# A change to a kernel

A Trainium2 kernel in Tile for eight cores. Each change is traced through the code before it is run; then its result is given, and at the end why.

## The inputs

From the reference program:

~~~python
kernel_name = 'mk_conv_preact_d2_conv_nchw32_4fd965'
def setup_float32(seed: int = 0):
    np.random.seed(seed)
    _w = jnp.asarray
    def _rec_inputs():
        import jax
        import jax.numpy as jnp
        _gk = jax.random.key(0)
        x = -0.00033 + 1 * jax.random.normal(jax.random.fold_in(_gk, 1), (8, 32, 252, 252), jnp.float32)
        return x
    x = _rec_inputs()
    def _L0_conv_setup():
        import jax, jax.numpy as jnp
        import numpy as np
        key = jax.random.key(0)
        k1, k2 = jax.random.split(key)
        x = jax.random.normal(k1, (8, 32, 252, 252), dtype=jnp.float32)
        weight = jax.random.normal(k2, (32, 32, 5, 5), dtype=jnp.float32)
        return {'x': x, 'weight': weight}
    _L0_conv_all = _L0_conv_setup()
    _L0_conv_in = {k: v for k, v in _L0_conv_all.items() if k in ('weight', )}
    del _L0_conv_all
    def _L1_conv_setup():
        import jax, jax.numpy as jnp
        import numpy as np
        key = jax.random.key(0)
        k1, k2 = jax.random.split(key)
        x = jax.random.normal(k1, (8, 32, 252, 252), dtype=jnp.float32)
        weight = jax.random.normal(k2, (32, 32, 5, 5), dtype=jnp.float32)
        return {'x': x, 'weight': weight}
    _L1_conv_all = _L1_conv_setup()
    _L1_conv_in = {k: v for k, v in _L1_conv_all.items() if k in ('weight', )}
    del _L1_conv_all
    return {
        "x": x,
        "L0_conv_weight": _L0_conv_in["weight"],
        "L1_conv_weight": _L1_conv_in["weight"],
    }
def setup_inputs():
    return {k: jnp.asarray(v).astype(jnp.bfloat16) for k, v in setup_float32(0).items()}
~~~

## The kernel

This version passes the check below.

~~~python
import numpy as np
import concourse.bass as bass
import concourse.tile as tile
from concourse import mybir
from concourse.libnrt import (
    PhysicalAddress,
    get_dma_mask_from_physical,
    logical_to_physical_core_id,
)
BF = mybir.dt.bfloat16
F32 = mybir.dt.float32
ALU = mybir.AluOpType
ACTF = mybir.ActivationFunctionType
GROUPS = [list(range(8))]
NIMG, C, H, W = 8, 32, 252, 252
EPS = 1e-5
TAPS = (0, 1, 2, 4, 3)
def input_shard_spec():
    return {}
def _tables():
    selm = np.zeros((8, 128, 2, 3, 16), np.float32)
    for k in range(8):
        for layer, off in ((0, -2), (1, -1)):
            for s in range(4):
                for c in range(32):
                    p = s * 32 + c
                    selm[k, p, layer, 0, c // 2] = 1.0
                    selm[k, p, layer, 1, c // 2] = -1.0 if 32 * k + off + s < 0 else 0.0
                    selm[k, p, layer, 2, c // 2] = 1.0 if 32 * k + off + 28 + s < H else 0.0
    sel2 = np.zeros((128, 16), np.float32)
    for p in range(128):
        sel2[p, (p % 32) // 2] = 1.0 / (2 * H * W)
    eq = np.zeros((2, 2, 128), np.float32)
    eq[0, 0] = 1.0
    eq[1, 1] = 1.0
    ident = np.tile(np.eye(32, dtype=np.float32), (1, 4))
    idm = np.zeros((128, 4, 128), np.float32)
    for o in range(32):
        for r in range(4):
            for s in range(4):
                a = 1.0 if s == r + 1 else 0.0
                b = 1.0 if (s == 0 and r == 3) else 0.0
                for m, v in enumerate((a, (a + b) / 2, (a - b) / 2, b)):
                    idm[s * 32 + o, m, r * 32 + o] = v
    core = np.zeros((8, 128, 2), np.int32)
    core[0, :, 0] = 1
    core[7, :, 1] = 1
    return selm, sel2, eq, ident, idm, core
def kernel(tc, ins, outs):
    nc = tc.nc
    x, w0, w1 = ins["x"], ins["L0_conv_weight"], ins["L1_conv_weight"]
    out = outs[0]
    Pool, SP = mybir.EngineType.Pool, mybir.EngineType.SP
    selm_np, sel2_np, eq_np, ident_np, idm_np, core_np = _tables()
    d_selm = nc.inline_tensor(selm_np.reshape(8, 128, 96))
    d_sel2 = nc.inline_tensor(sel2_np)
    d_eq = nc.inline_tensor(eq_np)
    d_ident = nc.inline_tensor(ident_np)
    d_idm = nc.inline_tensor(idm_np)
    d_core = nc.inline_tensor(core_np)
    from contextlib import ExitStack
    with ExitStack() as es:
        cst = es.enter_context(tc.sbuf_pool(name="cst", bufs=1))
        tp = es.enter_context(tc.sbuf_pool(name="tp", bufs=2))
        vp = es.enter_context(tc.sbuf_pool(name="vp", bufs=2))
        wp = es.enter_context(tc.sbuf_pool(name="wp", bufs=3))
        ep = es.enter_context(tc.sbuf_pool(name="ep", bufs=2))
        jp = es.enter_context(tc.sbuf_pool(name="jp", bufs=1))
        op = es.enter_context(tc.sbuf_pool(name="op", bufs=2))
        sp = es.enter_context(tc.sbuf_pool(name="sp", bufs=3))
        rb = es.enter_context(tc.sbuf_pool(name="rb", bufs=2))
        ps = es.enter_context(tc.psum_pool(name="ps", bufs=6))
        ps2 = es.enter_context(tc.psum_pool(name="ps2", bufs=2))
        dr = es.enter_context(tc.tile_pool(name="dr", bufs=3, space=bass.MemoryType.DRAM))
        es.enter_context(tc.manual_schedule())
        wraw = cst.tile([32, 2, 800], BF, name="wraw")
        ident_f = cst.tile([32, 128], F32, name="ident_f")
        idm_f = cst.tile([128, 4, 128], F32, name="idm_f")
        sel2 = cst.tile([128, 1, 16], F32, name="sel2")
        eq = cst.tile([2, 2, 128], F32, name="eq")
        selm = cst.tile([128, 2, 3, 16], F32, name="selm")
        corem = cst.tile([128, 2], mybir.dt.int32, name="corem")
        warm = cst.tile([128, 1], F32, name="warm")
        nc.vector.memset(warm[:], 1.0)
        nc.scalar.dma_start(out=ident_f[:], in_=d_ident[:, :])
        nc.scalar.dma_start(out=wraw[:, 0, :], in_=w0[:, :, :, :].rearrange("o i a b -> o (i a b)"))
        nc.scalar.activation(warm[:], warm[:], ACTF.Sqrt)
        xt = cst.tile([128, NIMG, 10, 256], BF, name="xt")
        regs = {}
        def on(eng):
            if eng.engine not in regs:
                pid = eng.partition_id()
                regs[eng.engine] = (pid, eng.snap(pid * 32), eng.snap(pid // 7), eng.snap((7 - pid) // 7))
            return regs[eng.engine]
        xf = x[:, :, :, :].rearrange("b c h w -> b c (h w)")
        def load_interior(b, s, eng):
            k32 = on(eng)[1]
            sh = 4 if s == 3 else 0
            src = xf[b, :, bass.ds((k32 + 2) * W + (sh - 1), 24 * W)].rearrange("c (j f) -> c j f", f=4 * W)
            o = s * W - sh
            eng.dma_start(out=xt[32 * s : 32 * s + 32, b, 1:7, :], in_=src[:, :, o : o + 256])
        core0 = {(0, 0): 2, (0, 1): 1}
        core7 = {(7, 2): 250, (7, 3): 249, (8, 0): 2, (8, 1): 1, (8, 2): 2, (8, 3): 3, (9, 0): 4, (9, 1): 5, (9, 2): 6, (9, 3): 7}
        def load_edge(b0, b1, j, s, eng):
            _, k32, e7, e0 = on(eng)
            base = 4 * j + s - 2
            full = (j, s) in ((0, 2), (7, 1))
            m, d = (252, 0) if full else (250, 1)
            row = k32 + (base - d + 2 * m)
            if (j, s) in core0:
                row = row + e0 * (core0[(j, s)] - base)
            if (j, s) in core7:
                row = row + e7 * (core7[(j, s)] - base - 224)
            row = row % m + d
            p = slice(32 * s, 32 * s + 32)
            if full:
                eng.dma_start(out=xt[p, b0:b1, j, 1:253], in_=x[b0:b1, :, bass.ds(row, 1), :].rearrange("b c o w -> c (b o) w"))
            else:
                eng.dma_start(out=xt[p, b0:b1, j, :], in_=xf[b0:b1, :, bass.ds(row * W - 1, 256)].rearrange("b c w -> c b w"))
        for s in range(4):
            load_interior(0, s, nc.scalar)
        for j in (0, 7):
            for s in range(4):
                load_edge(0, 2, j, s, nc.scalar if s == 3 else nc.sync)
        nc.gpsimd.dma_start(out=idm_f[:], in_=d_idm[:, :, :])
        nc.gpsimd.dma_start(out=sel2[:, 0, :], in_=d_sel2[:, :])
        nc.gpsimd.dma_start(out=eq[:], in_=d_eq[:, :, :])
        pid = on(nc.sync)[0]
        nc.sync.dma_start(out=selm[:].rearrange("p a b c -> p (a b c)"), in_=d_selm[bass.ds(pid, 1), :, :].rearrange("o p f -> (o p) f"))
        for j in (8, 9):
            for s in range(4):
                load_edge(0, 2, j, s, nc.sync)
        for s in range(4):
            load_interior(1, s, nc.scalar)
        nc.scalar.dma_start(out=wraw[:, 1, :], in_=w1[:, :, :, :].rearrange("o i a b -> o (i a b)"))
        nc.sync.dma_start(out=corem[:], in_=d_core[bass.ds(pid, 1), :, :].rearrange("o p f -> (o p) f"))
        for s in range(4):
            load_interior(2, s, nc.sync)
        for j in (0, 7, 8, 9):
            for s in range(4):
                load_edge(2, NIMG, j, s, nc.sync)
        for b in range(3, NIMG):
            for s in range(4):
                load_interior(b, s, nc.sync)
        ident = cst.tile([32, 128], BF, name="ident")
        nc.vector.tensor_copy(ident[:], ident_f[:])
        idm = cst.tile([128, 4, 128], BF, name="idm")
        nc.vector.tensor_copy(idm[:], idm_f[:])
        m16 = cst.tile([128, 2, 128], mybir.dt.int32, name="m16")
        nc.gpsimd.memset(m16[:], 0)
        for q in range(2):
            nc.vector.tensor_scalar(m16[:, q, :], m16[:, q, :], corem[:, q : q + 1], None, ALU.add)
        wb = cst.tile([128, 2, 4, 640], BF, name="wb")
        nc.gpsimd.memset(wb[:, :, 0, :], 0.0)
        nc.gpsimd.memset(wb[:, :, 3, :], 0.0)
        for l in range(2):
            wv = wraw[:, l, :].rearrange("o (i t) -> o i t", t=25)
            ta = ps.tile([128, 512], F32, name="strm")
            tb = ps.tile([128, 512], F32, name="strm")
            for t in range(25):
                src = wv[:, :, (t % 5) * 5 + TAPS[t // 5]]
                dst = ta[0:32, t * 32 : t * 32 + 32] if t < 15 else tb[0:32, (t - 15) * 32 : (t - 15) * 32 + 32]
                nc.tensor.matmul(dst, lhsT=src, rhs=ident[:, 0:32], start=True, stop=True)
            wt = cst.tile([32, 800], BF, name=f"wt{l}")
            nc.vector.tensor_copy(wt[:, 0:480], ta[0:32, 0:480])
            nc.scalar.copy(wt[:, 480:800], tb[0:32, 0:320])
            tc_ = ps.tile([128, 512], F32, name="strm")
            td = ps.tile([128, 512], F32, name="strm")
            nc.tensor.matmul(tc_[:, 0:480], lhsT=ident[:], rhs=wt[:, 0:480], start=True, stop=True)
            nc.tensor.matmul(td[:, 0:320], lhsT=ident[:], rhs=wt[:, 480:800], start=True, stop=True)
            wl = cst.tile([128, 5, 160], BF, name=f"wl{l}")
            nc.vector.tensor_copy(wl[:, 0:3, :], tc_[:, 0:480].rearrange("p (b f) -> p b f", b=3))
            nc.scalar.copy(wl[:, 3:5, :], td[:, 0:320].rearrange("p (b f) -> p b f", b=2))
            for s in range(4):
                p = slice(32 * s, 32 * s + 32)
                na = (s + 1) * 32
                nb = (4 - s) * 32
                wbA = wb[p, l, 0, :].rearrange("p (b f) -> p b f", b=5)
                wbB = wb[p, l, 3, :].rearrange("p (b f) -> p b f", b=5)
                nc.vector.tensor_copy(wbA[:, :, 0:na], wl[p, :, 160 - na : 160])
                nc.vector.tensor_copy(wbB[:, :, 128 - nb : 128], wl[p, :, 0:nb])
            nc.vector.tensor_tensor(wb[:, l, 1, :], wb[:, l, 0, :], wb[:, l, 3, :], ALU.add)
            nc.vector.tensor_tensor(wb[:, l, 2, :], wb[:, l, 0, :], wb[:, l, 3, :], ALU.subtract)
            nc.vector.tensor_scalar(wb[:, l, 1:3, :], wb[:, l, 1:3, :], 0.5, None, ALU.mult)
        def halo(eng, v):
            eng.tensor_copy(v[:, :, 0:1], v[:, :, 2:3])
            eng.tensor_copy(v[:, :, 253:254], v[:, :, 251:252])
            eng.tensor_copy(v[:, :, 254:255], v[:, :, 250:251])
            eng.tensor_copy(v[:, :, 255:256], v[:, :, 3:4])
        stt = cst.tile([128, 2, NIMG, 6, 2], F32, name="stt")
        nc.vector.memset(stt[:], 0.0)
        def square(v, j0, j1, acc):
            junk = jp.tile([128, 7, 252], BF, name="junk")
            nc.scalar.activation(junk[:, 0 : j1 - j0, :], v[:, j0:j1, 1:253], ACTF.Square, accum_out=acc)
        def total(v, j0, j1, acc, eng="act"):
            if eng == "act":
                junk = jp.tile([128, 7, 252], BF, name="junk")
                nc.scalar.activation(junk[:, 0 : j1 - j0, :], v[:, j0:j1, 1:253], ACTF.Copy, accum_out=acc)
            else:
                junk = jp.tile([128, 7, 252], BF, name="junk2")
                nc.vector.tensor_scalar(junk[:, 0 : j1 - j0, :], v[:, j0:j1, 1:253], 1.0, 0.0, ALU.mult, ALU.add, accum_out=acc)
        XREG = ((0, 0), (1, 1), (2, 2))
        YREG = ((0, 0), (1, 0), (2, 0), (3, 0), (4, 2), (5, 1))
        def xstats_part(b, n, eng="act"):
            j0, j1 = ((0, 7), (0, 1), (7, 8))[n]
            square(xt[:, b], j0, j1, stt[:, 0, b, n, 1:2])
            total(xt[:, b], j0, j1, stt[:, 0, b, n, 0:1], eng)
        def send(*which):
            pst = ps2.tile([128, 128], F32, name="pst")
            for q in range(2):
                l, b = which[min(q, len(which) - 1)]
                reg = YREG if l else XREG
                for n, (pair, region) in enumerate(reg):
                    nc.tensor.matmul(
                        pst[0:2, q * 16 : q * 16 + 16],
                        lhsT=stt[:, l, b, pair, :],
                        rhs=selm[:, l, region, :],
                        start=(n == 0),
                        stop=(n == len(reg) - 1),
                    )
            mine = sp.tile([2, 32], F32, name="mine")
            nc.scalar.copy(mine[:], pst[0:2, 0:32])
            every = sp.tile([2, 8, 32], F32, name="every")
            with tc.collective(replica_groups=GROUPS, shared_outs=[every[:]], sems=1, stream="stat") as cc:
                n = cc.remote_dma_broadcast_einops(every[:], mine[:], remote_sem=cc.sems[0], repeat="R p f -> S p R f")
                cc.wait_inc(cc.sems[0], n, acquire=[every[:]])
            return every
        def receive_a(every):
            tot = sp.tile([2, 32], F32, name="tot")
            nc.vector.tensor_reduce(tot[:], every[:].rearrange("q r f -> q f r"), mybir.AxisListType.X, ALU.add)
            return tot
        def receive_bc(tot):
            bc = ps2.tile([128, 128], F32, name="pst")
            for q in range(2):
                nc.tensor.matmul(bc[:, q * 32 : q * 32 + 32], lhsT=eq[:, q, :], rhs=tot[:], start=True, stop=True)
            return bc
        def receive_b(bc):
            tmp = sp.tile([128, 4, 16], F32, name="tmp")
            nc.vector.tensor_tensor(tmp[:], bc[:, 0:64].rearrange("p (a g) -> p a g", g=16), sel2[:].broadcast_to([128, 4, 16]), ALU.mult)
            mv = sp.tile([128, 4], F32, name="mv")
            nc.vector.tensor_reduce(mv[:], tmp[:], mybir.AxisListType.X, ALU.add)
            nsq = sp.tile([128, 2], F32, name="nsq")
            nc.vector.scalar_tensor_tensor(nsq[:], mv[:, 0:2], -1.0, mv[:, 0:2], ALU.mult, ALU.mult)
            nc.vector.tensor_tensor(nsq[:], nsq[:], mv[:, 2:4], ALU.add)
            nc.vector.tensor_scalar(nsq[:], nsq[:], 0.0, EPS, ALU.max, ALU.add)
            nc.scalar.activation(nsq[:], nsq[:], ACTF.Sqrt)
            hl = sp.tile([128, 2, 2], BF, name="hl")
            nc.vector.tensor_copy(hl[:, 0, :], mv[:, 0:2])
            nc.vector.tensor_tensor(hl[:, 1, :], mv[:, 0:2], hl[:, 0, :], ALU.subtract)
            return mv, nsq, hl
        def receive_c(mv, nsq, hl):
            rs = sp.tile([128, 2], F32, name="rs")
            nc.vector.reciprocal(rs[:], nsq[:])
            return [(mv[:, q : q + 1], rs[:, q : q + 1], hl[:, :, q]) for q in range(2)]
        def weights(l, gn):
            ws = wp.tile([128, 4, 640], BF, name="ws")
            nc.vector.tensor_scalar(ws[:, :, 512:640], wb[:, l, :, 512:640], gn[1], None, ALU.mult)
            nc.gpsimd.tensor_tensor(ws[:, :, 512:640], ws[:, :, 512:640], idm[:], ALU.add)
            nc.vector.tensor_scalar(ws[:, :, 0:512], wb[:, l, :, 0:512], gn[1], None, ALU.mult)
            return ws[:].rearrange("p m (b f) -> p m b f", b=5)
        def bias_of(wv, gn):
            bp = ps2.tile([128, 128], F32, name="pst")
            for b in range(5):
                nc.tensor.matmul(bp[:, 0:2], lhsT=wv[:, 1, b, :], rhs=gn[2], start=(b == 0), stop=(b == 4))
            bias = sp.tile([128, 2], F32, name="bias")
            nc.vector.tensor_reduce(bias[:, 1:2], bp[:, 0:2], mybir.AxisListType.X, ALU.add)
            nc.vector.scalar_tensor_tensor(bias[:, 0:1], bias[:, 1:2], -2.0, gn[0], ALU.mult, ALU.add)
            return bias[:, 0:1]
        def product(wv, t, m, t0, nt):
            strm = ps.tile([128, 512], F32, name="strm")
            for b in range(5):
                nc.tensor.matmul(
                    strm[:, 0 : nt * 252],
                    lhsT=wv[:, m, b, :],
                    rhs=t[:, m, t0 : t0 + nt, 4 - TAPS[b] : 256 - TAPS[b]],
                    start=(b == 0),
                    stop=(b == 4),
                )
            return strm[:, 0 : nt * 252].rearrange("p (t w) -> p t w", t=nt)
        def copy_out(s2, nt):
            c2 = ep.tile([128, 2, 252], F32, name="c2")
            nc.scalar.copy(c2[:, 0:nt], s2)
            return c2[:, 0:nt]
        def evac_mid(s1, c2, bias, nt, y1, acc):
            e = ep.tile([128, 2, 252], F32, name="e")
            nc.vector.scalar_tensor_tensor(e[:, 0:nt], c2, bias, s1, ALU.add, ALU.add)
            nc.vector.scalar_tensor_tensor(y1, s1, bias, c2, ALU.add, ALU.subtract, accum_out=acc)
            return e[:, 0:nt]
        def evac_end(st, e, y, acc):
            if acc is None:
                nc.vector.tensor_tensor(y, st, e, ALU.add)
            else:
                nc.vector.scalar_tensor_tensor(y, st, 1.0, e, ALU.mult, ALU.add, accum_out=acc)
        t0s, t1s, ys, w0s, w1s, gn0, gn1 = {}, {}, {}, {}, {}, {}, {}
        def t0_half(b, half, eng):
            v = xt[:, b]
            if half == 0:
                halo(eng, v)
                t0s[b] = tp.tile([128, 4, 3, 256], BF, name="t0")
            t = t0s[b]
            va = v[:, 0:9, :].rearrange("p (t i) w -> p i t w", i=3)
            v0, v1, v2 = va[:, 0], va[:, 1], va[:, 2]
            v3 = v[:, 1:10, :].rearrange("p (t i) w -> p i t w", i=3)[:, 2]
            if half == 0:
                eng.tensor_tensor(t[:, 2], v2, v1, ALU.subtract)
                eng.tensor_tensor(t[:, 1], v1, v2, ALU.add)
            else:
                eng.tensor_tensor(t[:, 0], v0, v2, ALU.subtract)
                eng.tensor_tensor(t[:, 3], v3, v1, ALU.subtract)
        def edges(b):
            y = ys[b]
            halo(nc.vector, y)
            yi = y[:].rearrange("p a b -> p (a b)").bitcast(mybir.dt.int32).rearrange("p (a b) -> p a b", a=9)
            nc.vector.copy_predicated(yi[0:32, 0], m16[64:96, 0, :], yi[64:96, 0])
            nc.vector.copy_predicated(yi[32:64, 7], m16[96:128, 1, :], yi[96:128, 6])
            nc.vector.copy_predicated(yi[64:96, 7], m16[64:96, 1, :], yi[64:96, 6])
            nc.vector.copy_predicated(yi[96:128, 7], m16[32:64, 1, :], yi[32:64, 8])
        def t1_all(b):
            v = ys[b]
            t = tp.tile([128, 4, 3, 256], BF, name="t1")
            t1s[b] = t
            va = v[:, 0:6, :].rearrange("p (t i) w -> p i t w", i=3)
            v0, v1, v2 = va[:, 0], va[:, 1], va[:, 2]
            v3 = v[:, 1:7, :].rearrange("p (t i) w -> p i t w", i=3)[:, 2]
            nc.vector.tensor_tensor(t[:, 2, 0:2], v2, v1, ALU.subtract)
            nc.vector.tensor_tensor(t[:, 1, 0:2], v1, v2, ALU.add)
            nc.vector.tensor_tensor(t[:, 0, 0:2], v0, v2, ALU.subtract)
            nc.vector.tensor_tensor(t[:, 3, 0:2], v3, v1, ALU.subtract)
            nc.vector.tensor_tensor(t[:, 1, 2], v[:, 7], v[:, 7], ALU.add)
            nc.vector.tensor_tensor(t[:, 0, 2], v[:, 6], v[:, 7], ALU.subtract)
            nc.vector.tensor_tensor(t[:, 3, 2], v[:, 8], v[:, 7], ALU.subtract)
        def gather(img, o):
            st = dr.tile([128, 2016], BF, name="st")
            sv = st[:].rearrange("(c q) f -> c (q f)", q=4).rearrange("c (g r w) -> r c g w", r=4, w=252)
            recv = rb.tile([128, 7, 2016], BF, name="recv")
            rq = [recv[32 * q : 32 * q + 32] for q in range(4)]
            sq = st[:].rearrange("(c q) f -> q c f", q=4)
            with tc.collective(replica_groups=GROUPS, shared_outs=[recv[:]], sems=4, stream="rows", alternate_barrier_sems=True) as cc:
                for arm in tc.SwitchCoreId([Pool, SP], n=128):
                    me = arm.logical % 8
                    base = arm.logical - me
                    def ph(r):
                        return logical_to_physical_core_id(base + r, 0, trn_type="TRN2")
                    if me != 0:
                        for g0, g1 in ((0, 6), (6, 8)):
                            for r in range(4):
                                nc.sync.dma_start(out=sv[r][:, g0:g1], in_=o[r * 32 : r * 32 + 32, g0:g1])
                        t = PhysicalAddress.from_phys(ph(0))
                        mask = get_dma_mask_from_physical(arm.pa.phys, ph(0))
                        for q in range(4):
                            cc.remote_dma(rq[q][:, me - 1], sq[q], remote_sem=cc.sems[q], pid=t.pnc, routing_id=t.rid, dma_engine_mask=mask)
                    else:
                        for r in range(4):
                            nc.sync.dma_start(out=out[img, :, 0:32, :].rearrange("c (g r) w -> r c g w", r=4)[r], in_=o[r * 32 : r * 32 + 32])
                        cc.wait_entry_barrier(synchronizes=[recv[:]])
                        tot = sum(bin(get_dma_mask_from_physical(ph(s), ph(0))).count("1") for s in range(1, 8))
                        mid = out[img, :, 32:224, :].rearrange("c (k q h) w -> q c k (h w)", q=4, h=8)
                        last = out[img, :, 224:252, :].rearrange("c h w -> c (h w)")
                        for q in range(4):
                            cc.wait_inc(cc.sems[q], tot, acquire=[rq[q]])
                            n = 2016 if q < 3 else 1008
                            nc.sync.dma_start(out=mid[q], in_=rq[q][:, 0:6])
                            nc.sync.dma_start(out=last[:, 2016 * q : 2016 * q + n], in_=rq[q][:, 6, 0:n])
        def phase_a(a, hooks):
            def hook(name):
                for f in hooks.get(name, ()):
                    f()
            wv, gn, t = w0s[a], gn0[a], t0s[a]
            y = vp.tile([128, 9, 256], BF, name="y")
            ys[a] = y
            yv = y[:].rearrange("p (t i) w -> p i t w", i=3)
            bias = None
            hook("start")
            for ch, (t0, nt) in enumerate(((0, 2), (2, 1))):
                dst = lambda i: yv[:, i, t0 : t0 + nt, 1:253]
                acc = lambda n: stt[:, 1, a, n, 0:1]
                s2 = product(wv, t, 2, t0, nt)
                c2 = copy_out(s2, nt)
                if bias is None:
                    bias = bias_of(wv, gn)
                s1 = product(wv, t, 1, t0, nt)
                e = evac_mid(s1, c2, bias, nt, dst(1), acc((1, 4)[ch]))
                hook(f"m1_{ch}")
                s0 = product(wv, t, 0, t0, nt)
                evac_end(s0, e, dst(0), acc((0, 3)[ch]))
                hook(f"m0_{ch}")
                s3 = product(wv, t, 3, t0, nt)
                evac_end(s3, e, dst(2), acc(2) if ch == 0 else None)
                hook(f"m3_{ch}")
            square(y, 0, 6, stt[:, 1, a, 0, 1:2])
            square(y, 0, 1, stt[:, 1, a, 5, 1:2])
            total(y, 0, 1, stt[:, 1, a, 5, 0:1])
            square(y, 6, 7, stt[:, 1, a, 1, 1:2])
            square(y, 7, 8, stt[:, 1, a, 4, 1:2])
            edges(a)
            hook("end")
        def phase_b(b, hooks):
            def hook(name):
                for f in hooks.get(name, ()):
                    f()
            wv, gn, t = w1s[b], gn1[b], t1s[b]
            o = op.tile([128, 8, 252], BF, name="o")
            ov = o[:, 0:6, :].rearrange("p (t i) w -> p i t w", i=3)
            s2 = product(wv, t, 2, 0, 2)
            c2 = copy_out(s2, 2)
            bias = bias_of(wv, gn)
            s1 = product(wv, t, 1, 0, 2)
            e = evac_mid(s1, c2, bias, 2, ov[:, 1], None)
            hook("m1")
            s0 = product(wv, t, 0, 0, 2)
            evac_end(s0, e, ov[:, 0], None)
            hook("m0")
            s3 = product(wv, t, 3, 0, 2)
            evac_end(s3, e, ov[:, 2], None)
            hook("m3")
            s1 = product(wv, t, 1, 2, 1)
            c1 = ep.tile([128, 2, 252], F32, name="c2")
            nc.scalar.activation(c1[:, 0:1], s1, ACTF.Identity, bias=bias)
            s0 = product(wv, t, 0, 2, 1)
            evac_end(s0, c1[:, 0:1], o[:, 6:7], None)
            s3 = product(wv, t, 3, 2, 1)
            evac_end(s3, c1[:, 0:1], o[:, 7:8], None)
            gather(b, o)
        box = {}
        def do_send(b):
            box[b] = send((1, b), *([(0, b + 2)] if b + 2 < NIMG else []))
        def do_recv_a(b):
            box[b] = receive_a(box[b])
        def do_recv_bc(b):
            box[b] = receive_bc(box[b])
        def do_recv_b(b):
            box[b] = receive_b(box[b])
        def do_recv_c(b):
            got = receive_c(*box[b])
            gn1[b] = got[0]
            w1s[b] = weights(1, gn1[b])
            if b + 2 < NIMG:
                gn0[b + 2] = got[1]
        def do_w0(b):
            if b < NIMG:
                w0s[b] = weights(0, gn0[b])
        def do_t0(b, half):
            if b < NIMG:
                t0_half(b, half, nc.gpsimd)
        def do_xstats(b, parts):
            if b < NIMG:
                for n in parts:
                    xstats_part(b, n)
        for n in range(3):
            xstats_part(0, n, "dve")
        ev0 = send((0, 0))
        t0_half(0, 0, nc.vector)
        t0_half(0, 1, nc.vector)
        for n in range(3):
            xstats_part(1, n, "dve")
        bc0 = receive_bc(receive_a(ev0))
        rb0 = receive_b(bc0)
        (gn0[0], _) = receive_c(*rb0)
        do_w0(0)
        ev1 = send((0, 1))
        t0_half(1, 0, nc.vector)
        t0_half(1, 1, nc.vector)
        def first_recv():
            (gn0[1], _) = receive_c(*receive_b(receive_bc(receive_a(ev1))))
            do_w0(1)
        phase_a(0, {"m3_0": [first_recv, lambda: do_xstats(2, (0, 1, 2))], "end": [lambda: t1_all(0), lambda: do_t0(2, 0), lambda: do_t0(2, 1)]})
        phase_a(
            1,
            {
                "m1_0": [lambda: do_send(0)],
                "m1_1": [lambda: do_recv_a(0), lambda: do_recv_bc(0), lambda: do_recv_b(0)],
                "m0_1": [lambda: do_recv_c(0)],
                "end": [lambda: do_xstats(3, (0, 1, 2))],
            },
        )
        for b in range(NIMG):
            a = b + 1
            if b > 0 and a < NIMG:
                phase_a(
                    a,
                    {
                        "start": [lambda: do_recv_a(b)],
                        "m1_0": [lambda: do_recv_bc(b), lambda: do_recv_b(b)],
                        "m0_0": [lambda: do_recv_c(b), lambda: do_t0(a + 1, 0)],
                    },
                )
            elif b > 0:
                do_recv_a(b)
                do_recv_bc(b)
                do_recv_b(b)
                do_recv_c(b)
            hooks = {}
            if a < NIMG:
                hooks = {
                    "m1": [lambda: do_send(a)] if a > 0 else [],
                    "m0": [lambda: do_w0(b + 2), lambda: do_t0(a + 1, 1) if b > 0 else None, lambda: do_xstats(a + 3, (0, 1)) if b > 0 else None],
                    "m3": [lambda: t1_all(a), lambda: do_xstats(a + 3, (2,)) if b > 0 else None],
                }
            if b == 0:
                hooks["m0"] = [lambda: do_w0(2), lambda: do_xstats(4, (0, 1, 2))]
            phase_b(b, hooks)
~~~

## The check

Each version is built for the chip and then run in the instruction-level simulator with its race detector on. The run must end, and the outputs must be finite and agree with the reference within bounds. A version can fail by a data race, a semaphore race, a deadlock, NaN or inf, wrong values, a read of memory that it has not written, or a refusal by the build. The simulator fills memory that was never written with NaN and refuses most reads of bytes that still belong to an earlier tile. Tile gives a tile its slot at its first write; tiles of one tag take their slots in the order in which the code first writes them, while other ready work may be reordered; a deadlock over slots is found when the kernel is built.

## Change 1, to the kernel above

~~~diff
--- before.py
+++ after.py
@@ -1,3 +1,4 @@
+import ml_dtypes
 import numpy as np
 import concourse.bass as bass
 import concourse.tile as tile
@@ -55,14 +56,14 @@
     d_selm = nc.inline_tensor(selm_np.reshape(8, 128, 96))
     d_sel2 = nc.inline_tensor(sel2_np)
     d_eq = nc.inline_tensor(eq_np)
-    d_ident = nc.inline_tensor(ident_np)
-    d_idm = nc.inline_tensor(idm_np)
+    d_ident = nc.inline_tensor(ident_np.astype(ml_dtypes.bfloat16))
+    d_idm = nc.inline_tensor(idm_np.astype(ml_dtypes.bfloat16))
     d_core = nc.inline_tensor(core_np)
     from contextlib import ExitStack
     with ExitStack() as es:
         cst = es.enter_context(tc.sbuf_pool(name="cst", bufs=1))
         tp = es.enter_context(tc.sbuf_pool(name="tp", bufs=2))
-        vp = es.enter_context(tc.sbuf_pool(name="vp", bufs=2))
+        vp = es.enter_context(tc.sbuf_pool(name="vp", bufs=3))
         wp = es.enter_context(tc.sbuf_pool(name="wp", bufs=3))
         ep = es.enter_context(tc.sbuf_pool(name="ep", bufs=2))
         jp = es.enter_context(tc.sbuf_pool(name="jp", bufs=1))
@@ -74,15 +75,15 @@
         dr = es.enter_context(tc.tile_pool(name="dr", bufs=3, space=bass.MemoryType.DRAM))
         es.enter_context(tc.manual_schedule())
         wraw = cst.tile([32, 2, 800], BF, name="wraw")
-        ident_f = cst.tile([32, 128], F32, name="ident_f")
-        idm_f = cst.tile([128, 4, 128], F32, name="idm_f")
+        ident = cst.tile([32, 128], BF, name="ident")
+        idm = cst.tile([128, 4, 128], BF, name="idm")
         sel2 = cst.tile([128, 1, 16], F32, name="sel2")
         eq = cst.tile([2, 2, 128], F32, name="eq")
         selm = cst.tile([128, 2, 3, 16], F32, name="selm")
         corem = cst.tile([128, 2], mybir.dt.int32, name="corem")
         warm = cst.tile([128, 1], F32, name="warm")
         nc.vector.memset(warm[:], 1.0)
-        nc.scalar.dma_start(out=ident_f[:], in_=d_ident[:, :])
+        nc.scalar.dma_start(out=ident[:], in_=d_ident[:, :])
         nc.scalar.dma_start(out=wraw[:, 0, :], in_=w0[:, :, :, :].rearrange("o i a b -> o (i a b)"))
         nc.scalar.activation(warm[:], warm[:], ACTF.Sqrt)
         xt = cst.tile([128, NIMG, 10, 256], BF, name="xt")
@@ -117,43 +118,44 @@
                 eng.dma_start(out=xt[p, b0:b1, j, 1:253], in_=x[b0:b1, :, bass.ds(row, 1), :].rearrange("b c o w -> c (b o) w"))
             else:
                 eng.dma_start(out=xt[p, b0:b1, j, :], in_=xf[b0:b1, :, bass.ds(row * W - 1, 256)].rearrange("b c w -> c b w"))
-        for s in range(4):
-            load_interior(0, s, nc.scalar)
-        for j in (0, 7):
-            for s in range(4):
-                load_edge(0, 2, j, s, nc.scalar if s == 3 else nc.sync)
-        nc.gpsimd.dma_start(out=idm_f[:], in_=d_idm[:, :, :])
+        nc.gpsimd.dma_start(out=wraw[:, 1, :], in_=w1[:, :, :, :].rearrange("o i a b -> o (i a b)"))
+        nc.gpsimd.dma_start(out=idm[:], in_=d_idm[:, :, :])
         nc.gpsimd.dma_start(out=sel2[:, 0, :], in_=d_sel2[:, :])
         nc.gpsimd.dma_start(out=eq[:], in_=d_eq[:, :, :])
+        for s in range(4):
+            load_interior(0, s, nc.sync)
+        for j, s in ((0, 2), (0, 3), (7, 0), (7, 1), (7, 2), (7, 3)):
+            load_edge(0, 3, j, s, nc.scalar)
+        for j, s in ((0, 0), (0, 1)):
+            load_edge(0, 3, j, s, nc.sync)
         pid = on(nc.sync)[0]
         nc.sync.dma_start(out=selm[:].rearrange("p a b c -> p (a b c)"), in_=d_selm[bass.ds(pid, 1), :, :].rearrange("o p f -> (o p) f"))
+        for s in range(4):
+            load_interior(1, s, nc.sync)
         for j in (8, 9):
             for s in range(4):
-                load_edge(0, 2, j, s, nc.sync)
+                load_edge(0, 3, j, s, nc.sync)
         for s in range(4):
-            load_interior(1, s, nc.scalar)
-        nc.scalar.dma_start(out=wraw[:, 1, :], in_=w1[:, :, :, :].rearrange("o i a b -> o (i a b)"))
+            load_interior(2, s, nc.sync)
         nc.sync.dma_start(out=corem[:], in_=d_core[bass.ds(pid, 1), :, :].rearrange("o p f -> (o p) f"))
         for s in range(4):
-            load_interior(2, s, nc.sync)
+            load_interior(3, s, nc.sync)
         for j in (0, 7, 8, 9):
             for s in range(4):
-                load_edge(2, NIMG, j, s, nc.sync)
-        for b in range(3, NIMG):
+                load_edge(3, NIMG, j, s, nc.sync)
+        for b in range(4, NIMG):
             for s in range(4):
                 load_interior(b, s, nc.sync)
-        ident = cst.tile([32, 128], BF, name="ident")
-        nc.vector.tensor_copy(ident[:], ident_f[:])
-        idm = cst.tile([128, 4, 128], BF, name="idm")
-        nc.vector.tensor_copy(idm[:], idm_f[:])
-        m16 = cst.tile([128, 2, 128], mybir.dt.int32, name="m16")
-        nc.gpsimd.memset(m16[:], 0)
-        for q in range(2):
-            nc.vector.tensor_scalar(m16[:, q, :], m16[:, q, :], corem[:, q : q + 1], None, ALU.add)
         wb = cst.tile([128, 2, 4, 640], BF, name="wb")
         nc.gpsimd.memset(wb[:, :, 0, :], 0.0)
         nc.gpsimd.memset(wb[:, :, 3, :], 0.0)
-        for l in range(2):
+        wl = cst.tile([128, 2, 5, 160], BF, name="wl")
+        def copy_on(eng, dst, src):
+            if eng is nc.scalar:
+                eng.copy(dst, src)
+            else:
+                eng.tensor_copy(dst, src)
+        def spread_weights(l, ea, eb):
             wv = wraw[:, l, :].rearrange("o (i t) -> o i t", t=25)
             ta = ps.tile([128, 512], F32, name="strm")
             tb = ps.tile([128, 512], F32, name="strm")
@@ -162,26 +164,31 @@
                 dst = ta[0:32, t * 32 : t * 32 + 32] if t < 15 else tb[0:32, (t - 15) * 32 : (t - 15) * 32 + 32]
                 nc.tensor.matmul(dst, lhsT=src, rhs=ident[:, 0:32], start=True, stop=True)
             wt = cst.tile([32, 800], BF, name=f"wt{l}")
-            nc.vector.tensor_copy(wt[:, 0:480], ta[0:32, 0:480])
-            nc.scalar.copy(wt[:, 480:800], tb[0:32, 0:320])
+            copy_on(ea, wt[:, 0:480], ta[0:32, 0:480])
+            copy_on(eb, wt[:, 480:800], tb[0:32, 0:320])
             tc_ = ps.tile([128, 512], F32, name="strm")
             td = ps.tile([128, 512], F32, name="strm")
             nc.tensor.matmul(tc_[:, 0:480], lhsT=ident[:], rhs=wt[:, 0:480], start=True, stop=True)
             nc.tensor.matmul(td[:, 0:320], lhsT=ident[:], rhs=wt[:, 480:800], start=True, stop=True)
-            wl = cst.tile([128, 5, 160], BF, name=f"wl{l}")
-            nc.vector.tensor_copy(wl[:, 0:3, :], tc_[:, 0:480].rearrange("p (b f) -> p b f", b=3))
-            nc.scalar.copy(wl[:, 3:5, :], td[:, 0:320].rearrange("p (b f) -> p b f", b=2))
+            copy_on(ea, wl[:, l, 0:3, :], tc_[:, 0:480].rearrange("p (b f) -> p b f", b=3))
+            copy_on(eb, wl[:, l, 3:5, :], td[:, 0:320].rearrange("p (b f) -> p b f", b=2))
+        def place_weights(l, ea, eb):
             for s in range(4):
                 p = slice(32 * s, 32 * s + 32)
                 na = (s + 1) * 32
                 nb = (4 - s) * 32
                 wbA = wb[p, l, 0, :].rearrange("p (b f) -> p b f", b=5)
                 wbB = wb[p, l, 3, :].rearrange("p (b f) -> p b f", b=5)
-                nc.vector.tensor_copy(wbA[:, :, 0:na], wl[p, :, 160 - na : 160])
-                nc.vector.tensor_copy(wbB[:, :, 128 - nb : 128], wl[p, :, 0:nb])
-            nc.vector.tensor_tensor(wb[:, l, 1, :], wb[:, l, 0, :], wb[:, l, 3, :], ALU.add)
-            nc.vector.tensor_tensor(wb[:, l, 2, :], wb[:, l, 0, :], wb[:, l, 3, :], ALU.subtract)
-            nc.vector.tensor_scalar(wb[:, l, 1:3, :], wb[:, l, 1:3, :], 0.5, None, ALU.mult)
+                copy_on(ea, wbA[:, :, 0:na], wl[p, l, :, 160 - na : 160])
+                copy_on(eb, wbB[:, :, 128 - nb : 128], wl[p, l, :, 0:nb])
+            ea.tensor_tensor(wb[:, l, 1, :], wb[:, l, 0, :], wb[:, l, 3, :], ALU.add)
+            ea.tensor_tensor(wb[:, l, 2, :], wb[:, l, 0, :], wb[:, l, 3, :], ALU.subtract)
+            ea.tensor_scalar(wb[:, l, 1:3, :], wb[:, l, 1:3, :], 0.5, None, ALU.mult)
+        m16 = cst.tile([128, 2, 128], mybir.dt.int32, name="m16")
+        nc.gpsimd.memset(m16[:], 0)
+        def core_masks():
+            for q in range(2):
+                nc.vector.tensor_scalar(m16[:, q, :], m16[:, q, :], corem[:, q : q + 1], None, ALU.add)
         def halo(eng, v):
             eng.tensor_copy(v[:, :, 0:1], v[:, :, 2:3])
             eng.tensor_copy(v[:, :, 253:254], v[:, :, 251:252])
@@ -401,6 +408,7 @@
             wv, gn, t = w1s[b], gn1[b], t1s[b]
             o = op.tile([128, 8, 252], BF, name="o")
             ov = o[:, 0:6, :].rearrange("p (t i) w -> p i t w", i=3)
+            hook("start")
             s2 = product(wv, t, 2, 0, 2)
             c2 = copy_out(s2, 2)
             bias = bias_of(wv, gn)
@@ -422,80 +430,133 @@
             evac_end(s3, c1[:, 0:1], o[:, 7:8], None)
             gather(b, o)
         box = {}
+        def xsq(b):
+            for n, (j0, j1) in enumerate(((0, 7), (0, 1), (7, 8))):
+                square(xt[:, b], j0, j1, stt[:, 0, b, n, 1:2])
+        def xsum(b, eng="dve"):
+            for n, (j0, j1) in enumerate(((0, 7), (0, 1), (7, 8))):
+                total(xt[:, b], j0, j1, stt[:, 0, b, n, 0:1], eng)
+        def xstats(b, parts=(0, 1, 2)):
+            if b < NIMG:
+                for n in parts:
+                    xstats_part(b, n)
         def do_send(b):
-            box[b] = send((1, b), *([(0, b + 2)] if b + 2 < NIMG else []))
-        def do_recv_a(b):
+            box[b] = send((1, b), *([(0, b + 2)] if 1 <= b < NIMG - 2 else []))
+        def recv_tot(b):
             box[b] = receive_a(box[b])
-        def do_recv_bc(b):
+        def recv_bc(b):
             box[b] = receive_bc(box[b])
-        def do_recv_b(b):
+        def recv_stats(b):
             box[b] = receive_b(box[b])
-        def do_recv_c(b):
+        def recv_w(b):
             got = receive_c(*box[b])
             gn1[b] = got[0]
             w1s[b] = weights(1, gn1[b])
-            if b + 2 < NIMG:
+            if 1 <= b < NIMG - 2:
                 gn0[b + 2] = got[1]
         def do_w0(b):
             if b < NIMG:
                 w0s[b] = weights(0, gn0[b])
-        def do_t0(b, half):
+        def do_t0(b, half, eng=None):
             if b < NIMG:
-                t0_half(b, half, nc.gpsimd)
-        def do_xstats(b, parts):
-            if b < NIMG:
-                for n in parts:
-                    xstats_part(b, n)
-        for n in range(3):
-            xstats_part(0, n, "dve")
+                t0_half(b, half, eng or nc.gpsimd)
+        spread_weights(0, nc.vector, nc.scalar)
+        place_weights(0, nc.vector, nc.gpsimd)
+        xsq(0)
+        xsum(0)
         ev0 = send((0, 0))
-        t0_half(0, 0, nc.vector)
-        t0_half(0, 1, nc.vector)
-        for n in range(3):
-            xstats_part(1, n, "dve")
+        spread_weights(1, nc.scalar, nc.scalar)
+        xsq(1)
+        do_t0(0, 0, nc.vector)
+        do_t0(0, 1, nc.vector)
+        xsum(1)
+        xsum(2)
         bc0 = receive_bc(receive_a(ev0))
         rb0 = receive_b(bc0)
+        xsq(2)
         (gn0[0], _) = receive_c(*rb0)
         do_w0(0)
-        ev1 = send((0, 1))
-        t0_half(1, 0, nc.vector)
-        t0_half(1, 1, nc.vector)
-        def first_recv():
-            (gn0[1], _) = receive_c(*receive_b(receive_bc(receive_a(ev1))))
+        ev1 = send((0, 1), (0, 2))
+        do_t0(1, 0, nc.vector)
+        do_t0(1, 1, nc.vector)
+        core_masks()
+        place_weights(1, nc.gpsimd, nc.gpsimd)
+        first = {}
+        def first_stats():
+            first["bc"] = receive_b(first["bc"])
+        def first_tot():
+            first["bc"] = receive_a(ev1)
+        def first_bc():
+            first["bc"] = receive_bc(first["bc"])
+        def first_w():
+            gn0[1], gn0[2] = receive_c(*first["bc"])
             do_w0(1)
-        phase_a(0, {"m3_0": [first_recv, lambda: do_xstats(2, (0, 1, 2))], "end": [lambda: t1_all(0), lambda: do_t0(2, 0), lambda: do_t0(2, 1)]})
+        phase_a(
+            0,
+            {
+                "m1_0": [first_tot],
+                "m3_0": [first_bc, first_stats],
+                "m1_1": [first_w],
+                "m3_1": [lambda: do_t0(2, 0), lambda: do_t0(2, 1)],
+                "end": [lambda: t1_all(0)],
+            },
+        )
         phase_a(
             1,
             {
-                "m1_0": [lambda: do_send(0)],
-                "m1_1": [lambda: do_recv_a(0), lambda: do_recv_bc(0), lambda: do_recv_b(0)],
-                "m0_1": [lambda: do_recv_c(0)],
-                "end": [lambda: do_xstats(3, (0, 1, 2))],
+                "m0_0": [lambda: do_send(0)],
+                "m3_0": [lambda: do_w0(2), lambda: xsum(3)],
+                "end": [lambda: xsq(3), lambda: t1_all(1), lambda: do_t0(3, 0), lambda: do_t0(3, 1)],
             },
         )
-        for b in range(NIMG):
+        phase_a(
+            2,
+            {
+                "start": [lambda: recv_tot(0)],
+                "m1_0": [lambda: recv_bc(0), lambda: recv_stats(0)],
+                "m0_0": [lambda: do_send(1), lambda: recv_w(0)],
+                "m3_0": [lambda: xsum(4)],
+                "end": [lambda: xsq(4)],
+            },
+        )
+        phase_b(
+            0,
+            {
+                "start": [lambda: recv_tot(1)],
+                "m1": [lambda: recv_bc(1), lambda: recv_stats(1)],
+                "m0": [lambda: do_send(2), lambda: recv_w(1), lambda: do_w0(3)],
+            },
+        )
+        phase_b(
+            1,
+            {
+                "start": [lambda: recv_tot(2)],
+                "m1": [lambda: recv_bc(2), lambda: recv_stats(2)],
+                "m0": [lambda: recv_w(2), lambda: do_w0(4), lambda: do_t0(4, 0)],
+                "m3": [lambda: t1_all(2), lambda: xstats(5), lambda: do_t0(4, 1)],
+            },
+        )
+        for b in range(2, NIMG):
             a = b + 1
-            if b > 0 and a < NIMG:
-                phase_a(
-                    a,
-                    {
-                        "start": [lambda: do_recv_a(b)],
-                        "m1_0": [lambda: do_recv_bc(b), lambda: do_recv_b(b)],
-                        "m0_0": [lambda: do_recv_c(b), lambda: do_t0(a + 1, 0)],
-                    },
-                )
-            elif b > 0:
-                do_recv_a(b)
-                do_recv_bc(b)
-                do_recv_b(b)
-                do_recv_c(b)
+            if a < NIMG:
+                hooks = {}
+                if b > 2:
+                    hooks = {
+                        "start": [lambda: recv_tot(b)],
+                        "m1_0": [lambda: recv_bc(b), lambda: recv_stats(b)],
+                        "m0_0": [lambda: recv_w(b), lambda: do_t0(a + 1, 0)],
+                    }
+                phase_a(a, hooks)
+            else:
+                recv_tot(b)
+                recv_bc(b)
+                recv_stats(b)
+                recv_w(b)
             hooks = {}
             if a < NIMG:
                 hooks = {
-                    "m1": [lambda: do_send(a)] if a > 0 else [],
-                    "m0": [lambda: do_w0(b + 2), lambda: do_t0(a + 1, 1) if b > 0 else None, lambda: do_xstats(a + 3, (0, 1)) if b > 0 else None],
-                    "m3": [lambda: t1_all(a), lambda: do_xstats(a + 3, (2,)) if b > 0 else None],
+                    "m1": [lambda: do_send(a)],
+                    "m0": [lambda: do_w0(b + 2) if b > 2 else None, lambda: do_t0(a + 1, 1) if b > 2 else None, lambda: xstats(a + 3, (0, 1))],
+                    "m3": [lambda: t1_all(a), lambda: xstats(a + 3, (2,))],
                 }
-            if b == 0:
-                hooks["m0"] = [lambda: do_w0(2), lambda: do_xstats(4, (0, 1, 2))]
             phase_b(b, hooks)
~~~

### Trace

1. The hunks, in order.
- `ml_dtypes` import; `d_ident` and `d_idm` become bf16; `vp` goes from 2 to 3 bufs (tag `y`).
- `ident` and `idm` are loaded directly as BF; `ident_f`, `idm_f` and two vector casts go.
- Loads are reordered: `w1` on gpsimd, six edges on scalar, edge groups 0:3 and 3:8, interiors 0..7 on sync.
- `wl` becomes one tile [128,2,5,160]; the weight code splits into `spread_weights` and `place_weights` with chosen engines; the `corem` adds to `m16` move into `core_masks`.
- `phase_b` gains hook "start".
- The driver is rewritten: `xsq`/`xsum`, send pairs, three `phase_a` calls before `phase_b(0)`, and a loop from b=2.

2. Constants. The identity holds 0 and 1; `idm` holds 0, 1, 0.5 and -0.5, all exact in bf16. `nc.scalar.dma_start(out=ident[:], ...)` is now BF to BF, so no cast falls on HWDGE, and `idm` moves on gpsimd likewise. Every reader now uses the name that the DMA writes. Closed.

3. Loads. Is any byte of `xt` left unwritten? Interiors: 0, 1, 2, 3, then `range(4, NIMG)`, so 0..7. Edges for images 0..2: j=0 s=2,3 and j=7 s=0..3 on scalar; j=0 s=0,1 on sync; j=8,9 all s on sync. That is 16 of 16 pairs; images 3..7 get all 16 from the second group. The `full` case omits columns 0 and 253..255, and `halo` writes these before the t0 reads. Statistics read only 1:253. Covered.

4. Weights. `spread_weights(0, nc.vector, nc.scalar)` and `(1, nc.scalar, nc.scalar)` read PSUM only on VectorE and ScalarE. `place_weights(1, nc.gpsimd, nc.gpsimd)` works on `wl` and `wb`, both SBUF, so the PSUM ban that the Trainium skill puts on GpSimd is not touched. Slices: s=0 gives na=32, nb=128; s=3 gives na=128, nb=32, same offsets as before, with the layer index added to `wl`. The rest of rows 0 and 3 comes from the memsets issued above. Row 1 and 2 are formed before layer 0's first `do_w0(0)` and layer 1's first `recv_w(0)`. Dependencies across Pool and vector are tracked accesses to `wb`. `copy_on` relies on `eng is nc.scalar`; the lines print nothing against that identity.

5. Send contents. ev0 has (0,0) after `xsq(0)`, `xsum(0)`. ev1 has (0,1),(0,2), after both calls for 1 and 2. S0 is (1,0) alone, q=1 duplicating it. S1 adds (0,3): `xsum(3)` and `xsq(3)` are in `phase_a(1)`, the send in `phase_a(2)`. S2 adds (0,4): done in `phase_a(2)`, sent in `phase_b(0)`. S3 adds (0,5): `xstats(5)` in `phase_b(1)`. S4 adds (0,6), written in `phase_b(2)`. S5 adds (0,7), written in `phase_b(3)`. S6 and S7 stand alone. The receive side stores `gn0[b + 2]` only for b=1..5, which matches.

6. Names before use. `phase_a(1)` uses `first_w`; `phase_a(2)` uses `gn0[2]` from it and `do_w0(2)`; `phase_a(3)` uses `do_w0(3)` after `recv_w(1)`; `phase_a(4)` uses `do_w0(4)` after `recv_w(2)`. For b=3 onward, `do_w0(b + 2)` gives 5, 6, 7. `phase_b(0)` has `w1s[0]` from `phase_a(2)`; t1 for 0, 1, 2 come from two "end" hooks and `phase_b(1)`. The b=2 iteration suppresses the t0 and w0 repeats by `b > 2`. Lambdas run inside their own iteration, so late binding of b does no harm.

7. Slots for t0, t1, y. t0(2) is written at "m3_1", after the last product of t0(0). t0(3) follows `phase_a(1)`, t0(4) follows `phase_a(2)`, t0(5) follows `phase_a(3)`. t1(2) is written in `phase_b(1)`, after `phase_b(0)` last read t1(0). y needs 0, 1, 2 with three bufs; y(3) starts after `t1_all(0)`. No forward dependence.

8. `sp` with three bufs. Receives R0(ev0), R1(ev1), R2(0), R3(1), R4(2), R5(3). R1's `mv` and `hl` must last to the bias of `phase_a(2)`; R4 takes that slot in `phase_b(1)`. R3 serves `gn0[3]` in `phase_a(3)`; R6 comes in `phase_a(5)`. `every` likewise: S1 reuses ev0's, S2 reuses ev1's, both already reduced. Each send's reduction precedes the next send.

9. `ws` with three bufs. Write order: w0(0), w0(1), w0(2), w1(0), w1(1), w0(3), w1(2), w0(4). w1(0) takes w0(0)'s slot, w1(1) takes w0(1)'s, w0(3) takes w0(2)'s, w1(2) takes w1(0)'s after `phase_b(0)`. w0(4) is written at "m0" of `phase_b(1)`, while w1(1) still has four products to serve and w0(3) awaits `phase_a(3)`. Does it cycle?

10. The vector stream stops at w0(4) until TensorE ends `phase_b(1)`. TensorE still has s3, s1, s0, s3 to issue. Those need four `strm` slots of six; the earlier s2, s1 and s0 are evacuated ahead of the stop. Their operands w1(1) and t1(1) are complete, and no TensorE instruction in between uses w0(4). Pool may stop behind it too, yet TensorE needs nothing from Pool there. So w1(1) is released and the stop ends; a stall, provided that a slot may wait on reads written later in the code, and the stated ordering lets other ready work go on. Next, w1(3) takes w0(3)'s slot and w0(5) takes w1(2)'s, without such a wait.

11. Collectives. Stream order is ev0, ev1, S0, S1, S2, G0, G1, S3, G2, and so on. G0 and G1 now have no send between them. The rows stream has `alternate_barrier_sems=True`, `recv` has two slots, and S3 falls before G2 reuses G0's; G6 and G7 also adjoin. Same program on every core keeps the order equal.

12. Space per partition: `y` adds 4608 bytes, the removed f32 tiles return 2560. `xt` 40960, `recv` 56448, t0 and t1 24576, `ws` 15360, `y` 13824, `wb` 10240 and the rest sum to near 203.8 thousand bytes, against about 208 KiB usable by the Trainium skill. PSUM stays at 6+2 banks.

13. No read precedes its writer and no value changes meaning. The riskiest new access is the write of w0(4) in `phase_b(1)`; it closes on the four remaining products fitting in `bufs=6` and needing nothing from vector. Residual risk is a slot deadlock there. The forecast is a pass.

Verdict before the run: it passes the check (chance of passing: 76 in 100).

### Result

The version passed the check.

## Why change 1 passed

A near version deadlocked:

~~~text
concourse.bass_interp.DeadlockException: Deadlock detected!
Tile t1_843 (needed by I-844, InstTensorTensor from kernel.py::332) is waiting for a slot of tag 't1' (without tag= or offset=, a tile's tag is its name) of pool 'tp' (bufs=2); all of that tag's slots are held by t1_556, t1_690.
If the tiles on a line above must be live at the same time, raise bufs= for their tag or give some of them another tag.
Core 0, ins I-845, InstTensorTensor from kernel.py::333 deadlocked waiting for instruction I-844, InstTensorTensor from kernel.py::332 to start in instruction I-845
[cut]
~~~

From that version to this one:

~~~diff
--- before.py
+++ after.py
@@ -517,5 +517,5 @@
                 "m0_0": [lambda: do_send(1), lambda: recv_w(0)],
                 "m3_0": [lambda: xsum(4)],
-                "end": [lambda: t1_all(2), lambda: xsq(4)],
+                "end": [lambda: xsq(4)],
             },
         )
@@ -534,5 +534,5 @@
                 "m1": [lambda: recv_bc(2), lambda: recv_stats(2)],
                 "m0": [lambda: recv_w(2), lambda: do_w0(4), lambda: do_t0(4, 0)],
-                "m3": [lambda: xstats(5), lambda: do_t0(4, 1)],
+                "m3": [lambda: t1_all(2), lambda: xstats(5), lambda: do_t0(4, 1)],
             },
         )
~~~

The place most easily broken is the two-slot tag `t1` in pool `tp` (bufs=2), now that three `phase_a` calls precede `phase_b(0)`. `t1_all(0)` and `t1_all(1)` run in the "end" hooks of `phase_a(0)` and `phase_a(1)` and fill both slots. Slot 0 is free only when the products of `phase_b(0)` have read `t1s[0]`.

Those products need `w1s[0]`, made by `recv_w(0)` in `phase_a(2)`, and every matmul of `phase_b(0)` is written after that call. The line that keeps it right is `"m3": [lambda: t1_all(2), lambda: xstats(5), lambda: do_t0(4, 1)]` in `phase_b(1)`: the third t1 is first written after all reads of `t1s[0]`.

The near version had `t1_all(2)` in the "end" hook of `phase_a(2)`, before `phase_b(0)`. Its message names that: `t1_843` waits for a slot held by `t1_556` and `t1_690`, likely images 0 and 1. The full cycle is cut from the message; likely, vector work that `phase_b(0)` needs is held behind the waiting subtraction. The rule, from the message: tiles that must be live together need as many slots.

On a chip. No chip run of this version is shown, and a pass in the simulator leaves that open.

The trace in hindsight. The forecast was right. Step 7 decided it: it placed t1(2) in `phase_b(1)`, after `phase_b(0)` last read t1(0), though the closing step ranked the `ws` wait as riskiest.
Step 10 holds: after the "m0" hook `phase_b(1)` has four products left, s3, s1, s0 and s3, and they fit in the six `strm` slots because s2, s1 and s0 of the same call are evacuated first.
Step 12's total was not formed term by term on the page; the build settles that space suffices.
The pass also settles the doubt over w0(4)'s slot and the order of collectives. The identity in `eng is nc.scalar` rested on an unseen line.

To carry over. When a reordering runs more producer phases before the first consumer, count the live tiles of each tag against bufs and check that the tile that reuses a slot is first written after the last read of the tile that held it, or that the reads still to come need nothing held behind that write.
